# A change to a kernel

A Trainium2 kernel in raw Bass for eight cores. Each change is traced through the code before it is run; then its result is given, and at the end why.

## The inputs

From the reference program:

~~~python
kernel_name = 'mk_recurrent_d2_jaxref_1024_1cded3'
~~~

The reference program's inputs, by name, type and shape, before any split over the cores:

~~~text
L0_attn_x: float32 [8, 2048, 1024]
L0_attn_Wq: float32 [16, 64, 1024]
L0_attn_bq: float32 [16, 64]
L0_attn_Wk: float32 [16, 64, 1024]
L0_attn_bk: float32 [16, 64]
L0_attn_Wv: float32 [16, 64, 1024]
L0_attn_bv: float32 [16, 64]
L0_ffn_w_gate: float32 [2816, 1024]
L0_ffn_w_up: float32 [2816, 1024]
L0_ffn_w_down: float32 [1024, 2816]
L1_attn_norm_w: float32 [1024]
L1_attn_A_w: float32 [1024, 1024]
L1_attn_A_b: float32 [1024]
L1_attn_B_w: float32 [1024, 1024]
L1_attn_C_w: float32 [1024, 1024]
L1_attn_D_w: float32 [1024, 1024]
L1_attn_out_w: float32 [1024, 1024]
L1_attn_out_b: float32 [1024]
L1_ffn_norm_weight: float32 [1024]
L1_ffn_gate_w: float32 [8, 1024]
L1_ffn_w1: float32 [8, 2048, 1024]
L1_ffn_b1: float32 [8, 2048]
L1_ffn_w2: float32 [8, 1024, 2048]
L1_ffn_b2: float32 [8, 1024]
~~~

## The kernel

This version passes the check below. Parts that the changes do not touch are left out, as marked.

~~~python
import numpy as np
import ml_dtypes
import concourse.bass as bass
import concourse.mybir as mybir
from concourse.bass_types import AP
from concourse.bass_utils import run_bass_kernel_spmd
F32 = mybir.dt.float32
BF16 = mybir.dt.bfloat16
I32 = mybir.dt.int32
U16 = mybir.dt.uint16
AF = mybir.ActivationFunctionType
ALU = mybir.AluOpType
AX = mybir.AxisListType
B, S, D = 8, 2048, 1024
NT = S // 128
ND = D // 128
H, HD = 16, 64
NP = H // 2
FFN_I = 2816
MOE_H = 2048
NE = 8
class _NullInst:
    def then_inc(self, *a, **k):
        return self
class _NullEng:
    def __getattr__(self, name):
        def f(*a, **k):
            return _NullInst()
        return f
class Ctr:
    def __init__(self, handle):
        self.h = handle
        self.v = 0
    def bump(self, n=1):
        self.v += n
        return self.v
# ... lines 37 to 39 left out
        self.which = which
# ... lines 41 to 53 left out
        def _(e):
            narrative(Prog("sync", e, sems))
        @block.gpsimd
        def _(e):
            narrative(Prog("gpsimd", e, sems))
        @block.tensor
        def _(e):
            narrative(Prog("tensor", e, sems))
        @block.vector
        def _(e):
            narrative(Prog("vector", e, sems))
        @block.scalar
        def _(e):
            narrative(Prog("scalar", e, sems))
def alloc_sems(nc, names):
    return {n: nc.semaphore(n).__enter__() for n in names}
SEM_NAMES = ["sx0", "sx1", "sw0", "sw1", "sw2", "sw3", "gw0", "gw1", "gw2",
             "gw3", "gpd", "sac", "sb2", "ted", "ved", "sed", "std0", "std1",
             "stx0", "stx1", "pod", "scs", "zfs", "tal"]
SEM_GROUPS = {"rings": 8, "wfs": 3, "xts": 8, "xrs": 3, "b2s": 2, "oss": 2, "gas": 4,
              "fin": 4, "xld": 4, "xtr": 4, "rowl": 3, "qbo": 3, "wqk": 2,
              "wvl": 1, "cst": 2, "sot": 2, "wdt": 1, "sld": 1, "xml": 1, "x1o": 1,
              "nwl": 1, "zst": 1, "tst": 1, "zld": 4, "wfl": 4, "owl": 2, "x2l": 4}
SEM_NAMES += [f"{g}{i}" for g, n in SEM_GROUPS.items() for i in range(n)]
class _NSWrap:
    def __init__(self, nc, pfx):
        self._nc = nc
        self._pfx = pfx
    def alloc_sbuf_tensor(self, name, shape, dtype, **kw):
        return self._nc.alloc_sbuf_tensor(self._pfx + name, shape, dtype, **kw)
    def alloc_sbuf_tensor_at(self, name, shape, dtype, **kw):
        return self._nc.alloc_sbuf_tensor_at(self._pfx + name, shape, dtype, **kw)
    def __getattr__(self, a):
        return getattr(self._nc, a)
def phase_barrier(p):
    ctrs = [getattr(p, n) for n in SEM_NAMES]
    for eng in (p.te, p.ve, p.se, p.gp, p.sy):
        for c in ctrs:
            if c.v > 0:
                eng.wait_ge(c.h, c.v)
def strided_ap(t, offset, dims):
    base = t[:].ap[0]
    return AP(t[:].tensor, t[:].offset + offset, [list(base)] + [list(d) for d in dims])
def done_by(inst, ctr, n=1):
    inst.then_inc(ctr.h, n)
    return (ctr, ctr.bump(n))
def after(eng, *tokens):
    for t in tokens:
        if t is not None:
            eng.wait_ge(t[0].h, t[1])
def make_shared(nc, base):
    at = [(base + 31) // 32 * 32]
    sh = {}
    for name, rows, cols, dtype, size in (
            ("ident", 128, 128, BF16, 2), ("identf", 128, 128, F32, 4),
            ("maskd", 128, 128, BF16, 2), ("ones", 128, 128, BF16, 2),
            ("tri", 128, 128, BF16, 2), ("bqs", 128, 8, F32, 4), ("bks", 128, 8, F32, 4),
            ("rs", 128, 8, F32, 4), ("bst", 128, 48, F32, 4), ("mv", 128, 2 * NT, F32, 4),
            ("rstd", 128, NT, F32, 4), ("c0", 128, NT, F32, 4), ("kon", 128, 8, F32, 4),
            ("bm", 128, 64, F32, 4), ("rc", 128, 64, F32, 4),
            ("mv1", 128, 2 * NT, F32, 4), ("rstd1", 128, NT, F32, 4),
            ("c01", 128, NT, F32, 4), ("rq", 128, NT, F32, 4), ("nn", 128, 8, F32, 4),
            ("cf", 128, 8, F32, 4), ("b1s", 128, 128, F32, 4), ("abs", 128, 8, F32, 4),
            ("nwa", 128, 8, F32, 4), ("nw2a", 128, 8, F32, 4),
            ("gwf", 128, ND * NE, F32, 4), ("gws", 128, ND * NE, BF16, 2),
            ("rcs", 128, 2 * NE, F32, 4), ("zcol", 128, 1, F32, 4),
            ("wt1", 128, NT, F32, 4), ("wt2", 128, NT, F32, 4), ("ps1", 128, NT, I32, 4),
            ("ps2", 128, NT, I32, 4), ("cnt", 128, 1, F32, 4), ("flag", 128, 1, I32, 4)):
        sh[name] = nc.alloc_sbuf_tensor_at("s_" + name, [rows, cols], dtype, offset=at[0])
        at[0] += (cols * size + 31) // 32 * 32
    return sh, at[0]
def make_l0(nc, dram, pq, sh, wa, pfx="a_"):
    x_h = dram["x"]
    s_h = dram["s0"]
    x1_h = dram["x1"]
    gu_h = dram["wgu"]
    wd_h = dram["wd_flat"]
    wp_h = dram["wd_pre"]
    wp_ = wp_h.ap()
    wd2 = AP(wp_.tensor, wp_.offset, [[FFN_I, D], [1, FFN_I]])
    KB = 1024
    def place(name, shape, dtype, off):
        return nc.alloc_sbuf_tensor_at(pfx + name, shape, dtype, offset=off)
    ident, identf, maskd, ones = sh["ident"], sh["identf"], sh["maskd"], sh["ones"]
    bqs, bks, rs, bst = sh["bqs"], sh["bks"], sh["rs"], sh["bst"]
    mv, rstd, c0, kon = sh["mv"], sh["rstd"], sh["c0"], sh["kon"]
    bm, rc = sh["bm"], sh["rc"]
    mv1, rstd1, c01, rq, nn, cf = (sh["mv1"], sh["rstd1"], sh["c01"], sh["rq"], sh["nn"],
                                   sh["cf"])
    xa = wa + 88 * KB
    ta = xa + 44 * KB
# ... lines 145 to 172 left out
    nw2b = place("nw2b", [128, D], F32, ma + 16 * KB)
    zb = place("zb", [128, D], BF16, ma + 20 * KB)
    tb = place("tb", [128, D], BF16, ma + 22 * KB)
    assert ma + 24 * KB <= ua + 64, (ma + 24 * KB, ua)
    SL = [(s * 512, min(512, FFN_I - s * 512)) for s in range(6)]
    UNITS = [("d", u, 0, 0) for u in range(22)]
# ... lines 179 to 182 left out
    NU = len(UNITS)
    def blocks(ap):
        return ap.rearrange("p (n w) -> p n w", w=16)
    def spread(ap):
        return AP(ap.tensor, ap.offset, [list(ap.ap[0]), list(ap.ap[1]), [0, 16]])
    def pair(t, off, stride, n, w):
        b = t[:]
        return AP(b.tensor, b.offset + off, [list(b.ap[0]), [stride, n], [1, w]])
    def narrative(p, layer1):
        V, A, T, G, Y = p.ve, p.se, p.te, p.gp, p.sy
        given = {}
        nxt = layer1(p, given)
        k_xl, k_xn, k_xT, k_xfree = {}, {}, {}, {}
        def load_x(i):
            after(Y, k_xn.get(i - 4))
            k_xl[i] = done_by(Y.dma_start(out=xt[i % 4][:],
                                          in_=x_h.ap()[i * 128:(i + 1) * 128, :]),
                              p.xld[i % 4], 16)
# ... lines 201 to 205 left out
        def load_wqk(hp, free=None):
            after(G, free)
            k_wqk[hp] = done_by(G.dma_start(
                out=wqk[hp % 2][:], in_=dram["wqk_t"].ap()[hp]), p.wqk[hp % 2], 16)
        def load_wv(g, free=None):
            after(G, free)
            k_wv[g] = done_by(G.dma_start(out=wv[:], in_=dram["wv_t"].ap()[g]),
                              p.wvl0, 16)
# ... lines 214 to 227 left out
        def stats(i):
# ... lines 229 to 243 left out
            k = done_by(G.tensor_tensor(c_, c_, kon[:, 4:5], ALU.mult), p.pod)
            after(A, k, k_xT.get(i - 4))
            k_xn[i] = done_by(A.activation(xnb[i % 4][:], xt[i % 4][:], AF.Identity,
                                           bias=c_, scale=r_), p.sed)
            after(Y, k_xn[i])
            k_xT[i] = done_by(Y.dma_start_transpose(
                out=xnT[:].rearrange("p (j s) -> p j s", j=ND)[:, :, i * 128:(i + 1) * 128],
                in_=xnb[i % 4][:]), p.xtr[i % 4], 16)
# ... lines 252 to 254 left out
        def load_row(u):
            if u >= NU:
                return
            kind, s, gu, r = UNITS[u]
            if kind == "d":
                src = wd_h.ap()[s * 128:(s + 1) * 128, :]
            elif kind == "x":
                src = x_h.ap()[0:128, :]
            else:
                r0 = gu * FFN_I + s * 512 + r * 128
                src = gu_h.ap()[r0:r0 + 128, :]
            after(Y, k_rfree.get(u - 3))
            k_rl[u] = done_by(Y.dma_start(out=row[u % 3][:], in_=src), p.rowl[u % 3], 16)
        def quant(t, q, nb, k_in, k_qb):
# ... lines 269 to 272 left out
            V.drain()
            yield 1.3
            V.tensor_scalar(b_, b_, 2.0 ** 66 / 6.0, 1e-12 * 2.0 ** 66, ALU.mult, ALU.max)
            V.drain()
            V.reciprocal(r_, b_)
            V.drain()
            yield 0.9
            V.scalar_tensor_tensor(blocks(t), blocks(t), 2.0 ** -60, spread(r_),
                                   ALU.mult, ALU.mult)
            V.drain()
            yield 1.35
            q16 = q.bitcast(U16)
            hi = t.bitcast(U16).rearrange("p (n two) -> p n two", two=2)[:, :, 1]
# ... lines 286 to 289 left out
            V.drain()
            yield 1.2
            k_done = done_by(V.scalar_tensor_tensor(
                blocks(q), blocks(q), 2.0 ** 60, spread(b_), ALU.mult, ALU.mult), p.ved)
            V.drain()
            yield 1.35
            return k_read, k_done
        k_wd = []
# ... lines 298 to 301 left out
        def weights():
            for u, (kind, s, gu, r) in enumerate(UNITS):
                n = nq[0]
                nq[0] += 1
                q = qb[n % 3]
                if u + 1 < NU and UNITS[u + 1][0] == "x":
                    x_ = row[(u + 1) % 3]
                    after(A, k_rl[u + 1])
                    k_xin[0] = done_by(A.activation(x_[:], x_[:], AF.Identity,
                                                    bias=c0[:, 0:1], scale=rstd[:, 0:1]),
                                       p.sed)
                k_rfree[u], k = yield from quant(row[u % 3][:], q[:], 64,
                                                 k_xin[0] if kind == "x" else k_rl[u],
                                                 k_qfree.get(n - 3))
# ... lines 316 to 338 left out
        def misc():
            n = nm[0]
            nm[0] += 1
            return 6 + n % 2
# ... lines 343 to 388 left out
        def quarter0(n):
            yield from proj_qk(0, n, 0)
            yield from proj_qk(0, n, 1)
            for i in range(4 * n, 4 * n + 4):
                yield from proj_v(0, i)
# ... lines 394 to 413 left out
        STEPS = [(hp, qt, kc) for hp in range(NP) for qt in range(4)
                 for kc in range(4 * qt + 4)]
        NS = len(STEPS)
        def shape(n):
            hp, qt, kc = STEPS[n]
            c = max(0, kc - 4 * qt) * 128
            return c, 512 - c
# ... lines 421 to 439 left out
        def expo(n):
            c, w = shape(n)
            after(A, k_S[n])
            k_ex[n] = done_by(A.activation(
                pair(ex[n % 3], c, 512, 2, w), pair(pq[2 * (n % 2)], c, 512, 2, w),
                AF.Exp), p.sed)
# ... lines 446 to 458 left out
        def sums_out(u, n):
            after(A, k_av[n], k_tr.get(u - 1))
            A.activation(sT[:, 0:512], pq[4][0:65, :], AF.Identity)
            k_sT[u] = done_by(A.activation(sT[:, 512:1024], pq[5][0:65, :], AF.Identity),
                              p.sed)
# ... lines 464 to 490 left out
        FW = [96 + 64 + 33] + [97] * 5 + [64, 0]
        wt = [0.35 + shape(n)[1] / 512 for n in range(NS)]
        WST = sum(wt[0:40])
# ... lines 494 to 507 left out
        def work(cost):
            spent[1] += cost
            while wleft[0] and spent[0] < spent[1]:
                c = next(wgen, None)
                if c is None:
                    wleft[0] = False
                else:
                    spent[0] += c
# ... lines 516 to 521 left out
        def filler(cost, until=None):
            fcost[1] += cost
            while fleft[0] and (fcost[0] < fcost[1] or (until and not until())):
                c = next(fill, None)
                if c is None:
                    fleft[0] = False
                else:
                    fcost[0] += c
        pend = []
        def step(n, look):
# ... lines 532 to 564 left out
            if pend and pend[0][1] <= n:
                while busy[0] and next(fill, None):
                    pass
                tail(pend.pop(0)[0])
# ... lines 569 to 585 left out
        def load_xr(t):
            if t >= NT:
                return
            r_ = row[(X1 + t) % 3]
            after(Y, k_rfree.get(X1 + t - 3))
            k_xr[t] = done_by(Y.dma_start(out=r_[:], in_=x_h.ap()[t * 128:(t + 1) * 128, :]),
                              p.rowl[(X1 + t) % 3], 16)
        def norm_x(t):
            if t >= NT:
                return
            r_ = row[(X1 + t) % 3]
            after(A, k_xr[t])
            k_xin[t] = done_by(A.activation(r_[:], r_[:], AF.Identity,
                                            bias=c0[:, t:t + 1], scale=rstd[:, t:t + 1]),
                               p.sed)
        k_gu, k_h, k_hT, k_dn, k_g, k_mx, k_x1, k_sl, k_xm = ({} for _ in range(9))
        def quant_x(t):
            n = nq[0]
            nq[0] += 1
            k_rfree[X1 + t], k = yield from quant(row[(X1 + t) % 3][:], qb[n % 3][:], 64,
                                                  k_xin[t], k_qfree.get(n - 3))
            after(Y, k, k_gu.get((t - 2, 5)))
            k_xq[t] = k_qfree[n] = done_by(Y.dma_start_transpose(
                out=xqT[t % 2][:].rearrange("p (j c) -> p j c", j=ND), in_=qb[n % 3][:]),
                p.qbo[n % 3], 16)
            load_xr(t + 3)
        PC = [(0, 1024), (1024, 1024), (2048, 768)]
        def quant_h(t, i):
            n = nq[0]
            nq[0] += 1
            o, w = PC[i]
            k_hq[t, i], k = yield from quant(hh[:, o:o + w], qb[n % 3][:, 0:w], w // 16,
                                             None, k_qfree.get(n - 3))
            after(Y, k, k_dn.get(t - 2))
            k_hT[t, i] = k_qfree[n] = done_by(Y.dma_start_transpose(
                out=hqT[t % 2][:, o:o + w].rearrange("p (j c) -> p j c", c=128),
                in_=qb[n % 3][:, 0:w]), p.qbo[n % 3], 16)
        k_hq = {}
        def gate_up(t, s):
            h0, hw = SL[s]
            b = 2 * ((6 * t + s) % 3)
            prev = (t, s - 3) if s >= 3 else (t - 1, s + 3)
            after(T, k_h.get(prev), k_xq[t])
            if t == 0:
                after(T, *k_ws[s])
                after(T, k_sT[31], k_so[31])
            for gu in range(2):
                o = s * 8192 + gu * ND * hw
                for j in range(ND):
                    inst = T.matmul(pq[b + gu][:, 0:hw], xqT[t % 2][:, j * 128:(j + 1) * 128],
                                    wgu[:, o + j * hw:o + (j + 1) * hw],
                                    start=(j == 0), stop=(j == ND - 1))
            k_gu[t, s] = done_by(inst, p.ted)
            h_ = hh[:, h0:h0 + hw]
            after(A, k_gu[t, s], k_hq.get((t - 1, s // 2)))
            k = done_by(A.activation(h_, pq[b][:, 0:hw], AF.Silu), p.sed)
            after(V, k)
            k_h[t, s] = done_by(V.tensor_tensor(h_, h_, pq[b + 1][:, 0:hw], ALU.mult), p.ved)
            V.drain()
        def down(t, half):
            b = 6 + half
            after(T, k_g.get((t - 1, half)), *(k_hT[t, i] for i in range(3)))
            if t == 0:
                after(T, k_wdT[-1], k_so[31])
            for j in range(22):
                inst = T.matmul(pq[b][:], hqT[t % 2][:, j * 128:(j + 1) * 128],
                                wdT[:, j * D + half * 512:j * D + (half + 1) * 512],
                                start=(j == 0), stop=(j == 21))
            k_dn[t] = done_by(inst, p.ted)
            after(A, k_dn[t], k_x1.get(t - 1), k_xr1.get(t - 1))
            k_g[t, half] = done_by(A.activation(gg[:, half * 512:(half + 1) * 512],
                                                pq[b][:], AF.Silu), p.sed)
        def load_sx(t):
            after(Y, k_mx.get(t - 1))
            if t == 0:
                after(Y, k_st[30], k_st[31], k_gu[0, 0])
                done_by(Y.dma_start(
                    out=nw2b[:], in_=dram["normw2_row"].ap().partition_broadcast(128)),
                    p.nwl0, 16)
            k_sl[t] = done_by(Y.dma_start(out=st[:],
                                          in_=s_h.ap()[t * 128:(t + 1) * 128, :]),
                              p.sld0, 16)
            k_xm[t] = done_by(Y.dma_start(out=xm[:],
                                          in_=x_h.ap()[t * 128:(t + 1) * 128, :]),
                              p.xml0, 16)
        k_cf, k_zs, k_xf, k_ts, k_xr1 = {}, {}, {}, {}, {}
        def mix(t):
            after(V, k_g[t, 0], k_g[t, 1], k_sl[t], k_xm[t])
            V.tensor_tensor(gg[:], gg[:], st[:], ALU.mult)
            V.drain()
            k_mx[t] = done_by(V.tensor_tensor(gg[:], gg[:], xm[:], ALU.add), p.ved)
            V.drain()
            after(Y, k_mx[t])
            k_x1[t] = given["x1", t] = done_by(Y.dma_start(
                out=x1_h.ap()[t * 128:(t + 1) * 128, :], in_=gg[:]), p.x1o0, 16)
            V.bn_stats(bst[:, 0:6], gg[:, 0:512])
            V.bn_stats(bst[:, 6:12], gg[:, 512:1024])
            V.drain()
            k = done_by(V.bn_aggr(mv1[:, 2 * t:2 * t + 2], bst[:, 0:12]), p.ved)
            V.drain()
            mean, var = mv1[:, 2 * t:2 * t + 1], mv1[:, 2 * t + 1:2 * t + 2]
            r_, c_, q_ = rstd1[:, t:t + 1], c01[:, t:t + 1], rq[:, t:t + 1]
            one2 = [list(nn[:].ap[0]), [0, 2]]
            after(G, k, k_kon, k_xr1.get(t - 1))
            k = done_by(G.tensor_tensor(r_, var, kon[:, 0:1], ALU.add), p.pod)
            after(G, k)
            k = done_by(G.tensor_tensor(r_, r_, kon[:, 2:3], ALU.pow), p.pod)
            after(G, k)
            G.tensor_tensor(c_, mean, r_, ALU.mult)
            k = done_by(G.tensor_tensor(nn[:, 4:5], var, r_, ALU.mult), p.pod)
            after(G, k)
            G.tensor_tensor(c_, c_, kon[:, 4:5], ALU.mult)
            k = done_by(G.tensor_tensor(nn[:, 4:5], nn[:, 4:5], r_, ALU.mult), p.pod)
            after(G, k)
            rr = AP(nn[:].tensor, nn[:].offset + 4, one2)
            k = done_by(G.tensor_tensor(nn[:, 0:2], rr, kon[:, 0:2], ALU.add), p.pod)
            after(G, k)
            k = done_by(G.tensor_tensor(nn[:, 2:4], nn[:, 0:2], kon[:, 2:4], ALU.pow), p.pod)
            after(G, k)
            G.tensor_tensor(cf[:, 0:2],
                            AP(r_.tensor, r_.offset, [list(r_.ap[0]), [0, 2]]), nn[:, 2:4], ALU.mult)
            k_cf[t] = done_by(G.tensor_tensor(cf[:, 2:4],
                                              AP(c_.tensor, c_.offset, [list(c_.ap[0]), [0, 2]]),
                                              nn[:, 2:4], ALU.mult), p.pod)
            k = done_by(G.tensor_tensor(q_, nn[:, 0:1], nn[:, 2:3], ALU.mult), p.pod)
            after(G, k)
            given["rq"] = done_by(G.tensor_tensor(q_, q_, nn[:, 3:4], ALU.mult), p.pod)
        def rows(t):
            after(A, k_cf[t], k_zs.get(t - 1))
            k = done_by(A.activation(zb[:], gg[:], AF.Identity, bias=cf[:, 2:3],
                                     scale=cf[:, 0:1]), p.sed)
            after(Y, k)
            k_zs[t] = given["z", t] = done_by(Y.dma_start(
                out=dram["z"].ap()[t * 128:(t + 1) * 128, :], in_=zb[:]), p.zst0, 16)
            after(A, k_xf.get(t - 1))
            k_xr1[t] = done_by(A.activation(xr[:], gg[:], AF.Identity, bias=cf[:, 3:4],
                                            scale=cf[:, 1:2]), p.sed)
            given["rows", t] = k_xr1[t]
        def token_rows(t):
            after(V, k_xr1[t], k_ts.get(t - 1))
            if t == 0:
                after(V, (p.nwl0, 16))
            k_xf[t] = done_by(V.tensor_tensor(tb[:], xr[:], nw2b[:], ALU.mult), p.ved)
            after(Y, k_xf[t])
            k_ts[t] = given["t", t] = done_by(Y.dma_start(
                out=dram["t"].ap()[t * 128:(t + 1) * 128, :], in_=tb[:]), p.tst0, 16)
        def run(gen):
            for _ in gen:
                pass
        def part(gen, cost):
            while cost > 0:
                c = next(gen, None)
                if c is None:
                    return
                cost -= c
        for t in range(1, 4):
            load_xr(t)
        norm_x(1)
        next(nxt)
        for t in range(NT):
            end = t == NT - 1
            gate_up(t, 0)
            if t >= 1:
                run(quant_h(t - 1, 2))
            if t >= 2:
                rows(t - 2)
            gate_up(t, 1)
            given["gu", 1] = k_gu[t, 1]
            if t >= 2:
                token_rows(t - 2)
            if end:
                next(nxt)
            if t + 1 < NT:
                run(quant_x(t + 1))
                norm_x(t + 2)
            gate_up(t, 2)
            given["gu", 2] = k_gu[t, 2]
            if end:
                next(nxt)
            run(quant_h(t, 0))
            gate_up(t, 3)
            given["gu", 3], given["h", 3] = k_gu[t, 3], k_h[t, 3]
            g1 = quant_h(t, 1)
            part(g1, 3.0)
            if t >= 1:
                down(t - 1, 0)
            gate_up(t, 4)
            given["h", 4] = k_h[t, 4]
            run(g1)
            if end:
                next(nxt)
            if t >= 1:
                down(t - 1, 1)
            gate_up(t, 5)
            if t >= 1:
                mix(t - 1)
            load_sx(t)
            if 1 <= t < (SLOTS // 128 + 3) // 4:
                next(nxt)
        run(quant_h(NT - 1, 2))
        rows(NT - 2)
        next(nxt)
        token_rows(NT - 2)
        down(NT - 1, 0)
        down(NT - 1, 1)
        given["dn"] = k_dn[NT - 1]
        given["g"] = k_g[NT - 1, 1]
        mix(NT - 1)
        rows(NT - 1)
        token_rows(NT - 1)
        for _ in nxt:
            pass
    return narrative
def _emit_layernorm(p, xn_out, xtile, stt, eps=1e-5, out2=None):
    p.ve.bn_stats(stt[:, 0:6], xtile[:, 0:512])
    p.ve.bn_stats(stt[:, 6:12], xtile[:, 512:1024])
    p.ve.drain()
    p.ve.bn_aggr(stt[:, 12:14], stt[:, 0:12])
    p.ve.drain()
    p.ve.tensor_scalar(stt[:, 14:15], stt[:, 13:14], eps, None, ALU.add) \
# ... lines 806 to 824 left out
def make_l1_attn(nc, dram, pq, pfx="c_"):
# ... lines 826 to 835 left out
    xt = [nc.alloc_sbuf_tensor(f"xt{i}", [128, D], F32) for i in range(2)]
    xn1t = [nc.alloc_sbuf_tensor(f"xn1t{i}", [128, D], F32) for i in range(2)]
    xn2b = [nc.alloc_sbuf_tensor(f"xn2b{i}", [128, D], BF16) for i in range(2)]
    tmp = nc.alloc_sbuf_tensor("tmp", [128, D], F32)
    xn2T = nc.alloc_sbuf_tensor("xn2T", [128, ND * S], BF16)
    hT = nc.alloc_sbuf_tensor("hT", [128, ND * S], BF16)
    wsl = [nc.alloc_sbuf_tensor(f"wsl{i}", [128, 4 * ND * 128], BF16) for i in range(2)]
    owT = nc.alloc_sbuf_tensor("owT", [128, ND * D], BF16)
    ab_sb = nc.alloc_sbuf_tensor("ab_sb", [128, 8], F32)
    nwb = nc.alloc_sbuf_tensor("nwb", [128, D], F32)
    obb = nc.alloc_sbuf_tensor("obb", [128, D], F32)
    nwr = nc.alloc_sbuf_tensor("nwr", [1, D], BF16)
    obr = nc.alloc_sbuf_tensor("obr", [1, D], BF16)
    onesb = nc.alloc_sbuf_tensor("onesb", [1, 128], BF16)
    ident = nc.alloc_sbuf_tensor("ident_s", [128, 128], BF16)
    stats = nc.alloc_sbuf_tensor("stats", [128, 32], F32)
    ga = nc.alloc_sbuf_tensor("ga", [128, S], F32)
    gb_ = nc.alloc_sbuf_tensor("gb_", [128, S], F32)
    gc = nc.alloc_sbuf_tensor("gc", [128, S], F32)
    gd = nc.alloc_sbuf_tensor("gd", [128, S], F32)
    hs_ = nc.alloc_sbuf_tensor("hs_", [128, S], F32)
    zcol = nc.alloc_sbuf_tensor("zcol", [128, 1], F32)
    s1t = [nc.alloc_sbuf_tensor(f"s1t{i}", [128, D], F32) for i in range(2)]
    def narrative(p):
# ... lines 860 to 967 left out
        for nk in range(ND):
# ... lines 969 to 981 left out
            for w in range(4):
                for ch in range(4):
                    bank = pq[(w * 4 + ch) % 2]
                    if not (nk == 0 and w == 0 and ch < 2):
                        p.te.wait_ge(p.sed.h, se_ev[(w * 4 + ch - 2) % 100]
                                     if False else se_gprev2)
                    for j in range(ND):
# ... lines 989 to 1076 left out
def make_l1_ffn(nc, dram, pq, pfx="d_"):
# ... lines 1078 to 1090 left out
    xt = [nc.alloc_sbuf_tensor(f"xt{i}", [128, D], F32) for i in range(2)]
    tmp = nc.alloc_sbuf_tensor("tmp", [128, D], F32)
    tb = [nc.alloc_sbuf_tensor(f"tb{i}", [128, D], BF16) for i in range(2)]
    tT = nc.alloc_sbuf_tensor("tT", [128, ND * S], BF16)
    acc = nc.alloc_sbuf_tensor("acc", [128, NT * D], F32)
    hTh = nc.alloc_sbuf_tensor("hTh", [128, NHC2 * 512], BF16)
    w1e = nc.alloc_sbuf_tensor("w1e", [128, ND * MOE_H], BF16)
    w2e = nc.alloc_sbuf_tensor("w2e", [128, NHC2 * D], BF16)
    gwTs = nc.alloc_sbuf_tensor("gwTs", [128, ND * NE], BF16)
    b1s = nc.alloc_sbuf_tensor("b1s", [128, 128], F32)
    b2r = nc.alloc_sbuf_tensor("b2r", [1, D], BF16)
    b2b = nc.alloc_sbuf_tensor("b2b", [128, D], F32)
    nwb = nc.alloc_sbuf_tensor("nwb", [128, D], F32)
    nwr = nc.alloc_sbuf_tensor("nwr", [1, D], BF16)
    onesb = nc.alloc_sbuf_tensor("onesb", [1, 128], BF16)
    ident = nc.alloc_sbuf_tensor("ident_s", [128, 128], BF16)
    stats = nc.alloc_sbuf_tensor("stats", [128, 32], F32)
    gl = nc.alloc_sbuf_tensor("gl", [128, NT * NE], F32)
    comb = nc.alloc_sbuf_tensor("comb", [128, NT * NE], F32)
    gsc = nc.alloc_sbuf_tensor("gsc", [128, 16], F32)
# ... lines 1111 to 1405 left out
            p.gp.dma_start(out=o_h.ap()[tc * 128:(tc + 1) * 128, :],
                           in_=otb[sl][:]).then_inc(stg[sl].h, 16)
            stg[sl].bump(16)
        p.sy.wait_ge(p.gw2.h, p.gw2.v)
        p.sy.wait_ge(p.gw3.h, p.gw3.v)
        p.sy.wait_ge(p.std0.h, p.std0.v)
        p.sy.wait_ge(p.std1.h, p.std1.v)
    return narrative
CAP = 640
NBLK = CAP // 128
SLOTS = NE * CAP
HALF = CAP // 2
K0 = 3
def make_l1(nc, dram, pq, sh, wa, pfx="e_"):
    x_h = dram["x1"]
    z_h = dram["z"]
    t_h = dram["t"]
    w_h = dram["wabcd_t"]
    o_h = dram["out"]
    xs_h = dram["xs"]
    os_h = dram["os"]
    w1_h = dram["w1T"]
    w2_h = dram["w2T"]
    b2_h = dram["b2_row"]
    KB = 1024
    def place(name, shape, dtype, off):
        return nc.alloc_sbuf_tensor_at(pfx + name, shape, dtype, offset=off)
    tri, ones, b1s, abs_ = sh["tri"], sh["ones"], sh["b1s"], sh["abs"]
    nwa, nw2a, gwf, gws = sh["nwa"], sh["nw2a"], sh["gwf"], sh["gws"]
    rcs, zcol, rstd, c0, rq = sh["rcs"], sh["zcol"], sh["rstd1"], sh["c01"], sh["rq"]
    wt1, wt2, ps1, ps2 = sh["wt1"], sh["wt2"], sh["ps1"], sh["ps2"]
    cnt, flag = sh["cnt"], sh["flag"]
    W8 = NT * NE
    zT = place("zT", [128, ND * S], BF16, wa)
    wf = [place(f"wf{i}", [128, D], F32, wa + (32 + 4 * i) * KB) for i in range(4)]
    wb = [place(f"wb{i}", [128, 4 * D], BF16, wa + (48 + 8 * i) * KB) for i in range(2)]
    gt = {}
    for k, n in enumerate("abcd"):
        gt[n] = [place(f"g{n}{i}", [128, 512], F32, wa + (64 + 4 * k + 2 * i) * KB)
                 for i in range(2)]
    hT = place("hT", [128, ND * S], BF16, wa + 80 * KB)
    ring = [place(f"ring{i}", [128, 4096], BF16, wa + (112 + 8 * i) * KB) for i in range(8)]
    tall = place("tall", [128, NT * D], BF16, wa + 144 * KB)
    hTe = place("hTe", [128, 16 * CAP], BF16, wa + 176 * KB)
    xTe = [place(f"xTe{i}", [128, ND * CAP], BF16, wa + (96 - 32 * i) * KB) for i in range(2)]
    b2b = [place("b2b0", [128, D], F32, wa + 74 * KB),
# ... lines 1452 to 1463 left out
    def temp(name, cols, dtype, nbytes):
        t = place(name, [128, cols], dtype, tmp[0])
        tmp[0] += nbytes
        return t
# ... lines 1468 to 1476 left out
    def b3(t, n, w):
        b = t[:]
        return AP(b.tensor, b.offset, [list(b.ap[0]), [1, n], [0, w]])
    def r3(t):
        return t[:].rearrange("p (t e) -> p t e", e=NE)
    def rc3(k):
        b = rcs[:]
        return AP(b.tensor, b.offset + k * NE, [list(b.ap[0]), [0, NT], [1, NE]])
    def two_banks(b):
        x = pq[b]
        return AP(x.tensor, x.offset, [list(x.ap[0]), [512, 2], [1, HALF]])
    def narrative(p, l0):
        V, A, T, G, Y = p.ve, p.se, p.te, p.gp, p.sy
# ... lines 1490 to 1494 left out
        V.memset(zcol[:], 0.0)
        yield
        after(V, k_con)
        k_gw = done_by(V.tensor_tensor(
            gws[:].rearrange("p (j e) -> p j e", e=NE),
            gwf[:].rearrange("p (j e) -> p j e", e=NE), b3(nw2a, ND, NE), ALU.mult), p.ved)
        after(A, k_zero)
        xs_rows = xs_h.ap().rearrange("(p r) d -> p r d", p=128)
        zr = zero[:]
        for r in range(0, SLOTS // 128, 4):
            n = min(4, SLOTS // 128 - r)
            k_fill = done_by(A.dma_start(
                out=xs_rows[:, r:r + n, :],
                in_=AP(zr.tensor, zr.offset, [list(zr.ap[0]), [0, n], [1, D]])), p.zfs, 16)
            yield
        k_zT = {}
        for g in range(3):
            after(Y, l0["z", 4 * g + 3], l0["gu", 1])
            k_zT[g] = done_by(Y.dma_start_transpose(
                out=zT[:].rearrange("p (j s) -> p j s", j=ND)[:, :, g * 512:(g + 1) * 512],
                in_=z_h.ap()[g * 512:(g + 1) * 512, :]), p.zld[g], 16)
        yield
        k_wf, k_wm = {}, {}
        k_w, ab_free = {}, {}
        def load_w(nk, free=None):
            for w in range(4):
                after(Y, k_wm.get((nk - 1, w)), free)
                k_wf[nk, w] = done_by(Y.dma_start(out=wf[w][:], in_=w_h.ap()[nk, w]),
                                      p.wfl[w], 16)
        def scale_w(nk, w):
            after(V, k_wf[nk, w])
            if w == 0:
                after(V, ab_free.get(nk - 2))
            k_w[nk] = k_wm[nk, w] = done_by(V.tensor_tensor(
                wb[nk % 2][:, w * D:(w + 1) * D].rearrange("p (j n) -> p j n", j=ND),
                wf[w][:].rearrange("p (j n) -> p j n", j=ND), b3(nwa, ND, 128),
                ALU.mult), p.ved)
        load_w(0, l0["gu", 2])
        yield
        after(V, l0["gu", 3])
        for w in range(4):
            scale_w(0, w)
        yield
        k_bank = {b: l0["h", 3 + b // 2] for b in range(4)}
        k_g = {n: {} for n in "abcd"}
        n_ch = [0]
        k_hT = {}
        carry = {}
        def chunk(nk, ch):
            w_ = wb[nk % 2]
            r = n_ch[0] % 2
            n_ch[0] += 1
            for n, w in (("d", 3), ("b", 1), ("a", 0), ("c", 2)):
                b = "dbac".index(n)
                bank = pq[b]
                after(T, k_bank.get(b), k_w[nk])
                if nk == 0:
                    after(T, k_zT[ch])
                for j in range(ND):
                    inst = T.matmul(bank[:], w_[:, w * D + j * 128:w * D + (j + 1) * 128],
                                    zT[:, j * S + ch * 512:j * S + (ch + 1) * 512],
                                    start=(j == 0), stop=(j == ND - 1))
                k_mm = done_by(inst, p.ted)
                g_ = gt[n][r]
                if n == "b":
                    after(V, k_mm, k_g["d"][r])
                    k_bank[b] = k_g["b"][r] = done_by(V.tensor_tensor(
                        g_[:], bank[:], gt["d"][r][:], ALU.mult), p.ved)
                    V.drain()
                    continue
                if n == "d":
                    after(A, k_mm, k_g["b"].get(r))
                    inst = A.activation(g_[:], bank[:], AF.Sigmoid)
                elif n == "a":
                    after(A, k_mm, k_hT.get(r))
                    inst = A.activation(g_[:], bank[:], AF.Sigmoid, bias=abs_[:, nk:nk + 1])
                else:
                    after(A, k_mm, k_hT.get(r))
                    inst = A.activation(g_[:], bank[:], AF.Sigmoid)
                k_bank[b] = k_g[n][r] = done_by(inst, p.sed)
                if n == "a":
                    after(V, k_g["a"][r])
                    init = zcol[:] if ch == 0 else carry[0]
                    V.tensor_tensor_scan(gt["b"][r][:], gt["a"][r][:], gt["b"][r][:],
                                         init, ALU.mult, ALU.add)
                    carry[0] = gt["b"][r][:, 511:512]
                    V.drain()
                elif n == "c":
                    after(V, k_g["c"][r])
                    k_hT[r] = done_by(V.tensor_tensor(
                        hT[:, nk * S + ch * 512:nk * S + (ch + 1) * 512],
                        gt["c"][r][:], gt["b"][r][:], ALU.mult), p.ved)
            ab_free[nk] = k_mm
        chunk(0, 0)
        load_w(1)
        yield
        for i in range(12, NT):
            after(Y, l0["z", i])
            k_zT[3] = done_by(Y.dma_start_transpose(
                out=zT[:].rearrange("p (j s) -> p j s", j=ND)[:, :, i * 128:(i + 1) * 128],
                in_=z_h.ap()[i * 128:(i + 1) * 128, :]), p.zld3, 16)
        after(Y, l0["t", NT - 1], l0["x1", NT - 1])
        k_tall = done_by(Y.dma_start(
            out=tall[:].rearrange("p (t d) -> p t d", d=D),
            in_=t_h.ap().rearrange("(t p) d -> p t d", p=128)), p.tal, 16)
        piece_tok, piece_free = {}, {}
        piece_next = [0]
        def load_piece():
            k = piece_next[0]
            if k >= 8 * NE:
                return
            piece_next[0] += 1
            e, i = k // 8, k % 8
            if k >= 8:
                after(G, piece_free[k - 8])
            if i < 4:
                d_ = ring[i][:].rearrange("p (j h) -> p j h", j=ND)
                s_ = w1_h.ap()[e].rearrange("(j p) h -> p j h", p=128) \
                    [:, :, i * 512:(i + 1) * 512]
            else:
                q = i - 4
                d_ = ring[i][:].rearrange("p (j d) -> p j d", j=4)
                s_ = w2_h.ap()[e].rearrange("(j p) d -> p j d", p=128) \
                    [:, 4 * q:4 * q + 4, :]
            piece_tok[k] = done_by(G.dma_start(out=d_, in_=s_), p.rings[k % 8], 16)
        after(G, l0["dn"])
        for i in range(4):
            load_piece()
        for ch in range(1, 4):
            chunk(0, ch)
            scale_w(1, ch - 1)
        scale_w(1, 3)
        lgp = pq[6]
        after(T, l0["g"], k_gw)
        for tc in range(NT):
            for j in range(ND):
                inst = T.matmul(lgp[:, tc * NE:(tc + 1) * NE],
                                zT[:, j * S + tc * 128:j * S + (tc + 1) * 128],
                                gws[:, j * NE:(j + 1) * NE],
                                start=(j == 0), stop=(j == ND - 1))
        k_lg = done_by(inst, p.ted)
        def top(src, one, best):
            V.tensor_reduce(best[:], r3(src), axis=AX.X, op=ALU.max)
            V.drain()
            V.tensor_tensor(r3(rk), r3(src), b3(best, NT, NE), ALU.is_equal)
            V.drain()
            V.tensor_tensor(r3(rk), r3(rk), rc3(0), ALU.mult)
            V.drain()
            V.tensor_reduce(mx[:], r3(rk), axis=AX.X, op=ALU.max)
            V.drain()
            V.tensor_tensor(r3(one), rc3(0), b3(mx, NT, NE), ALU.is_equal)
            V.drain()
        load_w(2)
        chunk(1, 0)
        after(V, k_lg, l0["rq"])
        V.tensor_tensor(r3(lg), lgp[:, 0:W8].rearrange("p (t e) -> p t e", e=NE),
                        b3(rq, NT, NE), ALU.mult)
        V.drain()
        top(lg, oh1, m1)
        V.scalar_tensor_tensor(ta[:], oh1[:], -1e30, lg[:], ALU.mult, ALU.add)
        V.drain()
        top(ta, oh2, m2)
        k_m = done_by(V.tensor_tensor(msk[:], oh1[:], oh2[:], ALU.add), p.ved)
        k_d = done_by(V.tensor_tensor(m1[:], m1[:], m2[:], ALU.subtract), p.ved)
        after(A, k_d)
        A.activation(wt1[:], m1[:], AF.Sigmoid)
        k_wt = done_by(A.activation(wt2[:], m1[:], AF.Sigmoid, scale=-1.0), p.sed)
# ... lines 1662 to 1693 left out
        for tc in range(NT):
            for ps in (ps1, ps2):
                k_sc = done_by(G.indirect_dma_start(
                    out=xs_h.ap(), out_offset=bass.IndirectOffsetOnAxis(ps[:, tc:tc + 1], 0),
                    in_=tall[:, tc * D:(tc + 1) * D], in_offset=None,
                    bounds_check=last_slot, oob_is_err=False), p.scs, 16)
        for w in range(2):
            scale_w(2, w)
        for ch in range(2, 4):
            chunk(1, ch)
            scale_w(2, ch)
        for nk in range(2, K0):
            load_w(nk + 1)
            for ch in range(4):
                chunk(nk, ch)
                scale_w(nk + 1, ch)
        k_first = k_hT[(n_ch[0] - 1) % 2]
        k_wfree = k_wm[K0, 3]
        k_xT, k_mm1 = {}, {}
        def load_xT(e):
            if e < NE:
                after(Y, k_mm1.get(e - 2), k_sc if e == 0 else None,
                      k_first if e < 2 else None)
                k_xT[e] = done_by(Y.dma_start_transpose(
                    out=xTe[e % 2][:].rearrange("p (j c) -> p j c", j=ND),
                    in_=xs_h.ap()[e * CAP:(e + 1) * CAP, :]), p.xrs[e % 2], 16)
        k_b2, b2_free = {}, {}
        def load_b2(e):
            after(Y, b2_free.get(e - 2), k_first if e < 2 else None)
            k_b2[e] = done_by(Y.dma_start(
                out=b2b[e % 2][:],
                in_=b2_h.ap()[:, e * D:(e + 1) * D].partition_broadcast(128)),
                p.b2s[e % 2], 16)
        load_b2(0)
        load_xT(0)
        after(G, k_sc)
        for i in range(4):
            load_piece()
        k_h, k_mm2, k_o = {}, {}, {}
        ost_n = [0]
        for e in range(NE):
            if e + 1 < NE:
                load_b2(e + 1)
            load_xT(e + 1)
            after(T, k_xT[e])
            for hc in range(16):
                b = (hc % 2) * 2
                if hc % 4 == 0:
# ... lines 1742 to 1787 left out
                    out=os_h.ap()[s0:s0 + 128, :], in_=o_[:]), p.oss[ost_n[0] % 2], 16)
                ost_n[0] += 1
            b2_free[e] = k_mm2[b]
            for q in range(4):
                piece_free[e * 8 + 4 + q] = k_mm
            for q in range(4):
                load_piece()
        k_moe = k_mm
        k_oall = [k_o[ost_n[0] - 2], k_o[ost_n[0] - 1]]
        k_gy, gb_free, k_xg = {}, {}, {}
        def gather_pair(tc):
            r = tc % 2
            after(Y, k_moe if tc == 0 else None)
            k_xg[tc] = done_by(Y.dma_start(
                out=gy[:, tc * D:(tc + 1) * D], in_=x_h.ap()[tc * 128:(tc + 1) * 128, :]),
                p.xts[tc % 8], 16)
            after(G, *(k_oall if tc == 0 else ()))
            after(G, gb_free.get(tc - 2))
            ks = []
            for n, (ps, buf) in enumerate(((ps1, gb0), (ps2, gb1))):
                ks.append(done_by(G.indirect_dma_start(
                    out=buf[r][:], out_offset=None, in_=os_h.ap(),
                    in_offset=bass.IndirectOffsetOnAxis(ps[:, tc:tc + 1], 0),
                    bounds_check=last_slot, oob_is_err=False), p.gas[2 * r + n], 16))
            return ks
        def gate_tile(tc, ks):
            r = tc % 2
            g_ = gy[:, tc * D:(tc + 1) * D]
            after(A, k_xg[tc])
            k = done_by(A.activation(g_, g_, AF.Identity, bias=c0[:, tc:tc + 1],
                                     scale=rstd[:, tc:tc + 1]), p.sed)
            after(V, k, *ks)
            V.scalar_tensor_tensor(g_, gb0[r][:], wt1[:, tc:tc + 1], g_,
                                   ALU.mult, ALU.add)
            V.drain()
            k_gy[tc] = gb_free[tc] = done_by(V.scalar_tensor_tensor(
                g_, gb1[r][:], wt2[:, tc:tc + 1], g_, ALU.mult, ALU.add), p.ved)
        k_pair = {}
        load_w(K0 + 1, k_oall[0])
        after(Y, k_oall[1])
        for tc in range(2):
            k_pair[tc] = gather_pair(tc)
        seen = [0]
        def gate_step():
            seen[0] += 1
            tc = seen[0] - 3
            if 0 <= tc < NT:
                gate_tile(tc, k_pair[tc])
                if tc + 2 < NT:
                    k_pair[tc + 2] = gather_pair(tc + 2)
        k_ow = {}
        def load_ow(i, free):
            after(G, *free)
            k_ow[i] = done_by(G.dma_start(
                out=ow[i][:].rearrange("p (j n) -> p j n", j=4),
                in_=dram["outwT"].ap()[i * 512:(i + 1) * 512, :]
                .rearrange("(j p) n -> p j n", p=128)), p.owl[i], 16)
        for nk in range(K0, ND):
            if K0 < nk < ND - 1:
                load_w(nk + 1)
            for ch in range(4):
                chunk(nk, ch)
                if nk + 1 < ND:
                    scale_w(nk + 1, ch)
                gate_step()
            if nk == ND - 2:
# ... lines 1854 to 1859 left out
        def load_x(tc):
            if tc < NT:
                after(Y, k_ab if tc % 4 >= 2 else None, k_moe, b2_free[NE - 1],
                      k_x2f.get(tc - 4))
                k_x2[tc] = done_by(Y.dma_start(
                    out=xt2[tc % 4][:], in_=x_h.ap()[tc * 128:(tc + 1) * 128, :]),
                    p.x2l[tc % 4], 16)
# ... lines 1867 to 1870 left out
        for tc in range(NT):
# ... lines 1872 to 1882 left out
            g_ = gy[:, tc * D:(tc + 1) * D]
            after(A, k_gy[tc])
            k_s = done_by(A.activation(g_, g_, AF.Silu), p.sed)
            for half in range(2):
# ... lines 1887 to 1910 left out
_EXT_INPUTS = [
# ... lines 1912 to 1922 left out
_INTERNALS = [("s0", [S, D]), ("x1", [S, D]), ("xn1", [S, D]), ("s1", [S, D]),
              ("os", [SLOTS, D])]
_INTERNALS_BF = [("wd_pre", [FFN_I, D]), ("xs", [SLOTS, D]), ("z", [S, D]), ("t", [S, D])]
def build_fused():
    nc = bass.Bass("TRN2", target_bir_lowering=False)
    dram = {}
    for n, sh in _EXT_INPUTS:
        dram[n] = nc.dram_tensor(n, sh, F32, kind="ExternalInput")
    for n, sh in _INTERNALS:
        dram[n] = nc.dram_tensor(n, sh, F32, kind="Internal")
    for n, sh in _INTERNALS_BF:
        dram[n] = nc.dram_tensor(n, sh, BF16, kind="Internal")
    dram["out"] = nc.dram_tensor("out", [S, D], F32, kind="ExternalOutput")
    psum = nc.alloc_psum_tensor("psum", [128, 4096], F32)
    pq = [psum[:, 512 * i:512 * (i + 1)] for i in range(8)]
    sems = alloc_sems(nc, SEM_NAMES)
    base = nc.sbuf_base
    sh, wa = make_shared(nc, base)
    narrA = make_l0(nc, dram, pq, sh, wa)
    narrE = make_l1(nc, dram, pq, sh, wa)
    nc.sbuf_base = base
    narrC = make_l1_attn(nc, dram, pq)
    nc.sbuf_base = base
    narrD = make_l1_ffn(nc, dram, pq)
    def narrative(p):
        narrA(p, narrE)
        with p.eng.If(p.eng.value_load(sh["flag"][0:1, 0:1])):
            phase_barrier(p)
            narrC(p)
            phase_barrier(p)
            narrD(p)
# ... lines 1954 to 2026 left out
def kernel(**inputs):
    shared, x = _prep_inputs(inputs)
    nc = build_fused()
    maps = [dict(shared, x=np.ascontiguousarray(x[b])) for b in range(B)]
    res = run_bass_kernel_spmd(nc, maps, core_ids=list(range(B)))
    return np.stack([r["out"] for r in res.results])
~~~

## The check

Each version is built for the chip and then run in the instruction-level simulator with its race detector on. The run must end, and the outputs must be finite and agree with the reference within bounds. A version can fail by a data race, a semaphore race, a deadlock, NaN or inf, wrong values, a read of memory that it has not written, or a refusal by the build. The simulator fills memory that was never written with NaN and refuses most reads of bytes that still belong to an earlier tile.

## Change 1, to the kernel above

~~~diff
--- before.py
+++ after.py
@@ -121,7 +121,9 @@
             ("ps2", 128, NT, I32, 4), ("cnt", 128, 1, F32, 4), ("flag", 128, 1, I32, 4)):
         sh[name] = nc.alloc_sbuf_tensor_at("s_" + name, [rows, cols], dtype, offset=at[0])
         at[0] += (cols * size + 31) // 32 * 32
-    return sh, at[0]
+    wa = at[0]
+    sh["zT"] = nc.alloc_sbuf_tensor_at("s_zT", [128, ND * S], BF16, offset=wa)
+    return sh, wa
 def make_l0(nc, dram, pq, sh, wa, pfx="a_"):
     x_h = dram["x"]
     s_h = dram["s0"]
@@ -715,8 +717,15 @@
             k = done_by(A.activation(zb[:], gg[:], AF.Identity, bias=cf[:, 2:3],
                                      scale=cf[:, 0:1]), p.sed)
             after(Y, k)
-            k_zs[t] = given["z", t] = done_by(Y.dma_start(
-                out=dram["z"].ap()[t * 128:(t + 1) * 128, :], in_=zb[:]), p.zst0, 16)
+            if t < NT - 3:
+                k_zs[t] = done_by(Y.dma_start(
+                    out=dram["z"].ap()[t * 128:(t + 1) * 128, :], in_=zb[:]), p.zst0, 16)
+            else:
+                after(Y, k_gu[NT - 1, 1])
+                k_zs[t] = done_by(Y.dma_start_transpose(
+                    out=sh["zT"][:].rearrange("p (j s) -> p j s", j=ND)
+                    [:, :, t * 128:(t + 1) * 128], in_=zb[:]), p.zst0, 16)
+            given["z", t] = k_zs[t]
             after(A, k_xf.get(t - 1))
             k_xr1[t] = done_by(A.activation(xr[:], gg[:], AF.Identity, bias=cf[:, 3:4],
                                             scale=cf[:, 1:2]), p.sed)
@@ -745,16 +754,14 @@
         for t in range(NT):
             end = t == NT - 1
             gate_up(t, 0)
+            if t >= 2:
+                mix(t - 2)
             if t >= 1:
-                run(quant_h(t - 1, 2))
-            if t >= 2:
-                rows(t - 2)
+                load_sx(t - 1)
             gate_up(t, 1)
             given["gu", 1] = k_gu[t, 1]
             if t >= 2:
-                token_rows(t - 2)
-            if end:
-                next(nxt)
+                rows(t - 2)
             if t + 1 < NT:
                 run(quant_x(t + 1))
                 norm_x(t + 2)
@@ -762,7 +769,11 @@
             given["gu", 2] = k_gu[t, 2]
             if end:
                 next(nxt)
+            if t >= 2:
+                token_rows(t - 2)
             run(quant_h(t, 0))
+            if end:
+                next(nxt)
             gate_up(t, 3)
             given["gu", 3], given["h", 3] = k_gu[t, 3], k_h[t, 3]
             g1 = quant_h(t, 1)
@@ -777,19 +788,18 @@
             if t >= 1:
                 down(t - 1, 1)
             gate_up(t, 5)
-            if t >= 1:
-                mix(t - 1)
-            load_sx(t)
+            run(quant_h(t, 2))
             if 1 <= t < (SLOTS // 128 + 3) // 4:
                 next(nxt)
-        run(quant_h(NT - 1, 2))
+        mix(NT - 2)
+        load_sx(NT - 1)
+        next(nxt)
         rows(NT - 2)
-        next(nxt)
-        token_rows(NT - 2)
         down(NT - 1, 0)
         down(NT - 1, 1)
         given["dn"] = k_dn[NT - 1]
         given["g"] = k_g[NT - 1, 1]
+        token_rows(NT - 2)
         mix(NT - 1)
         rows(NT - 1)
         token_rows(NT - 1)
@@ -1415,7 +1425,7 @@
 NBLK = CAP // 128
 SLOTS = NE * CAP
 HALF = CAP // 2
-K0 = 3
+K0 = 4
 def make_l1(nc, dram, pq, sh, wa, pfx="e_"):
     x_h = dram["x1"]
     z_h = dram["z"]
@@ -1436,7 +1446,7 @@
     wt1, wt2, ps1, ps2 = sh["wt1"], sh["wt2"], sh["ps1"], sh["ps2"]
     cnt, flag = sh["cnt"], sh["flag"]
     W8 = NT * NE
-    zT = place("zT", [128, ND * S], BF16, wa)
+    zT = sh["zT"]
     wf = [place(f"wf{i}", [128, D], F32, wa + (32 + 4 * i) * KB) for i in range(4)]
     wb = [place(f"wb{i}", [128, 4 * D], BF16, wa + (48 + 8 * i) * KB) for i in range(2)]
     gt = {}
@@ -1507,13 +1517,6 @@
                 out=xs_rows[:, r:r + n, :],
                 in_=AP(zr.tensor, zr.offset, [list(zr.ap[0]), [0, n], [1, D]])), p.zfs, 16)
             yield
-        k_zT = {}
-        for g in range(3):
-            after(Y, l0["z", 4 * g + 3], l0["gu", 1])
-            k_zT[g] = done_by(Y.dma_start_transpose(
-                out=zT[:].rearrange("p (j s) -> p j s", j=ND)[:, :, g * 512:(g + 1) * 512],
-                in_=z_h.ap()[g * 512:(g + 1) * 512, :]), p.zld[g], 16)
-        yield
         k_wf, k_wm = {}, {}
         k_w, ab_free = {}, {}
         def load_w(nk, free=None):
@@ -1529,8 +1532,17 @@
                 wb[nk % 2][:, w * D:(w + 1) * D].rearrange("p (j n) -> p j n", j=ND),
                 wf[w][:].rearrange("p (j n) -> p j n", j=ND), b3(nwa, ND, 128),
                 ALU.mult), p.ved)
+        k_zT = {}
+        def load_z(g):
+            after(Y, l0["z", 4 * g + 3], l0["gu", 1])
+            k_zT[g] = done_by(Y.dma_start_transpose(
+                out=zT[:].rearrange("p (j s) -> p j s", j=ND)[:, :, g * 512:(g + 1) * 512],
+                in_=z_h.ap()[g * 512:(g + 1) * 512, :]), p.zld[g], 16)
         load_w(0, l0["gu", 2])
         yield
+        load_z(0)
+        yield
+        load_z(1)
         after(V, l0["gu", 3])
         for w in range(4):
             scale_w(0, w)
@@ -1549,7 +1561,7 @@
                 bank = pq[b]
                 after(T, k_bank.get(b), k_w[nk])
                 if nk == 0:
-                    after(T, k_zT[ch])
+                    after(T, k_zT[ch], k_z12 if ch == 3 else None)
                 for j in range(ND):
                     inst = T.matmul(bank[:], w_[:, w * D + j * 128:w * D + (j + 1) * 128],
                                     zT[:, j * S + ch * 512:j * S + (ch + 1) * 512],
@@ -1585,14 +1597,15 @@
                         hT[:, nk * S + ch * 512:nk * S + (ch + 1) * 512],
                         gt["c"][r][:], gt["b"][r][:], ALU.mult), p.ved)
             ab_free[nk] = k_mm
+        load_z(2)
+        after(Y, l0["z", 12])
+        k_z12 = done_by(Y.dma_start_transpose(
+            out=zT[:].rearrange("p (j s) -> p j s", j=ND)[:, :, 1536:1664],
+            in_=z_h.ap()[1536:1664, :]), p.zld3, 16)
         chunk(0, 0)
         load_w(1)
         yield
-        for i in range(12, NT):
-            after(Y, l0["z", i])
-            k_zT[3] = done_by(Y.dma_start_transpose(
-                out=zT[:].rearrange("p (j s) -> p j s", j=ND)[:, :, i * 128:(i + 1) * 128],
-                in_=z_h.ap()[i * 128:(i + 1) * 128, :]), p.zld3, 16)
+        k_zT[3] = l0["z", NT - 1]
         after(Y, l0["t", NT - 1], l0["x1", NT - 1])
         k_tall = done_by(Y.dma_start(
             out=tall[:].rearrange("p (t d) -> p t d", d=D),
@@ -1617,7 +1630,7 @@
                 s_ = w2_h.ap()[e].rearrange("(j p) d -> p j d", p=128) \
                     [:, 4 * q:4 * q + 4, :]
             piece_tok[k] = done_by(G.dma_start(out=d_, in_=s_), p.rings[k % 8], 16)
-        after(G, l0["dn"])
+        after(G, l0["dn"], k_zT[3])
         for i in range(4):
             load_piece()
         for ch in range(1, 4):
@@ -1646,7 +1659,7 @@
             V.drain()
         load_w(2)
         chunk(1, 0)
-        after(V, k_lg, l0["rq"])
+        after(V, k_lg, l0["rq"], l0["t", NT - 1])
         V.tensor_tensor(r3(lg), lgp[:, 0:W8].rearrange("p (t e) -> p t e", e=NE),
                         b3(rq, NT, NE), ALU.mult)
         V.drain()
@@ -1726,7 +1739,7 @@
                 p.b2s[e % 2], 16)
         load_b2(0)
         load_xT(0)
-        after(G, k_sc)
+        after(G, k_sc, k_xT[0])
         for i in range(4):
             load_piece()
         k_h, k_mm2, k_o = {}, {}, {}
~~~

### Trace

1. The diff in order.
- `make_shared`: returns the same `wa`; adds `sh["zT"]` (32 KiB bf16) at `wa`.
- `rows`: for t = 13, 14, 15 `zb` is transposed straight into `zT`, still on `zst0`.
- Main loop: `mix`, `load_sx`, `rows`, `token_rows`, `quant_h(t, 2)` and the `next(nxt)` calls move.
- Tail: `mix(14)`, `load_sx(15)`, `next`, `rows(14)`, `down(15)`, `token_rows(14)`.
- `K0` goes from 3 to 4.
- `make_l1`: `zT` becomes the shared tensor; `load_z` replaces the three early transposes; `k_z12` covers rows 1536 to 1663; `k_zT[3]` becomes `l0["z", 15]`.
- Added waits: G on `k_zT[3]`, V on `l0["t", 15]`, G on `k_xT[0]`.

2. Shared `zT`. Same address and size as the old `place("zT", ..., wa)`. Weight column offsets are `s * 8192` bf16, 16 KiB per slice, so `zT` covers slices 0 and 1 of `wgu`. The new transposes are preceded by `after(Y, k_gu[NT - 1, 1])`. The first is in `rows(13)` at t = 15, after `gate_up(15, 1)`, so that token exists. TensorE matmuls complete in order, so slice 0 is finished too.

3. Operand legality of `dma_start_transpose` from `zb`. The input is [128, 1024] bf16 in SBUF, the output is 8 blocks of 128 columns at a byte offset of 256·t, and the issuer is the sync queue. This is the shape already used by `k_xT` from `xnb`. The Trainium skill (DMA page) warns of two transposing streams in flight; every transpose printed here is issued by `Y`, so there is one stream.

4. Can two DMAs in flight meet one `zst0` wait? `rows(t)` has `after(A, k_cf[t], k_zs.get(t - 1))` before writing `zb`, and Y waits for that activation. DMA t therefore starts after DMA t-1 landed. The value 16·16 = 256 for t = 15 means all sixteen have landed, so `k_zT[3]` also covers 13 and 14.

5. Who writes each `zT` column? Groups 0 to 2 come from `load_z`, which waits on z 3, 7 and 11. Tile 12 goes through DRAM because 12 < 13, and `k_z12` waits for it. Tiles 13 to 15 are direct. `chunk(0, 3)` waits `k_zT[3]` and `k_z12`, and the logits matmuls follow on T. `k_z12` is bound before `chunk(0, 0)`. All columns are written before being read.

6. Generator trips. The first `next` stops after the `zcol` memset. The call before the main loop issues fill r = 0, and trips t = 1 to 9 issue fills r = 4 to 36. At t = 15, the call after `gate_up(15, 2)` issues `load_w(0, l0["gu", 2])`, whose token is set. The call after `quant_h(15, 0)` issues `load_z(0)`. The call after `gate_up(15, 4)` issues `load_z(1)` and the `scale_w` calls after `gu 3`. The tail call issues `load_z(2)`, the `k_z12` transpose, `chunk(0, 0)` and `load_w(1)`, with z 11 and z 12 set. The rest runs in the final `for`, where z 15 is set. No key read there is missing.

7. Moved `mix`. At trip t: `mix(t-2)`, `load_sx(t-1)`, `rows(t-2)`, `token_rows(t-2)`, then `down(t-1, ...)`.
- t = 2: `mix(0)` needs `k_sl[0]`, from `load_sx(0)` at t = 1, and `k_g[0, *]`, from `down(0)` at t = 1. Both are set.
- Middle, t = 8: `down(7)` waits `k_x1[6]` and `k_xr1[6]`, both emitted earlier in that trip. So `gg` is not overwritten under its readers. `mix(6)` waits `k_xr1[5]` before reusing `nn` and `cf`.
- Last: after the loop come `mix(14)`, `load_sx(15)` waiting `k_mx[14]`, `rows(14)`, then `down(15)` with both tokens of 14 present.

`xr`: `rows(14)` sees `k_xf[13]`, and `rows(15)` sees `k_xf[14]`, because `token_rows(14)` precedes it. `tb` is guarded by `k_ts`. The `nwl0` wait of `token_rows(0)` at t = 2 follows the load at t = 1.

8. Moved `quant_h(t, 2)`. It reads `hh` 2048 to 2815, slices 4 and 5, after `gate_up(t, 5)` on the same V queue with its drain. `gate_up(t+1, 4)` then waits `k_hq[t, 2]`. Its `hqT` write waits `k_dn[t-2]`, last set by half 1 in trip t-1. `down(t)` waits three `k_hT[t, i]`. The `qb` ring follows `nq`, and `k_qfree.get(n - 3)` exists in every case.

9. Can the new order deadlock? Each `after` names a token already created earlier in the one narrative, so waits point backwards only. No cycle can form.

10. Removed waits: Y no longer waits z 13 to 15 before `k_tall`. Does `tall` (144 to 176 KiB) cover `zb`? `zb` is placed at `ma + 20 * KB`, but the line that sets `ma` is left out. `wgu` takes 0 to 88 KiB and the next 44 KiB is the size of `wdT`. `ta` is at 132 KiB; `xqT` 4, `hqT` 11, `hh` 11, `row` 12 and `qb` 6 sum to 44 KiB, but the lines that place them are left out. `zb` is in a separate block with `tb`. That does not settle the overlap. Readers of the other buffers finish before `l0["t", 15]`, through `k_xr1[15]` and `down(15)`.

11. Added V wait on t 15. It orders `tb` reads before the routing temporaries; z 15 reaches V through `k_lg`. The G waits only delay loads, and both tokens exist.

12. `K0 = 4`, weights. The pre-loop runs nk = 2, 3 with `load_w(3)` and `load_w(4)`; `k_wm[4, 3]` is set. Afterwards `load_w(5)`, and the guard `K0 < nk < ND - 1` gives 6 and 7. All eight are loaded once. `hT` for nk 0 to 3 is 80 to 96 KiB, and `xTe[0]` starts at exactly 96 KiB, `xTe[1]` at 64 KiB behind `k_first`. Sixteen chunks rather than twelve keep the parity of `n_ch`.

13. `K0 = 4`, gating. `gate_step` handles `tc = seen[0] - 3`. Five passes gave 20 calls, reaching tile 15 at call 18. Four passes give 16 calls, reaching tile 13. The final loop reads `k_gy[tc]` up to 15. Are tiles 14 and 15 gated elsewhere? `k_pair[14]` and `k_pair[15]` do get issued, at tiles 12 and 13. Lines 1854 to 1859, 1867 to 1870 and 1872 to 1882 are left out, and a further `gate_step()` there would finish both tiles in time. If none exists, the lookup fails while the kernel is built. The printed lines cannot close this; a step counter kept apart from `nk`, and a layout with room for exactly four `hT` blocks, suit a `K0` meant to vary.

14. Weighing. The reordering, semaphores and `zT` coverage close on printed lines. Two points rest on unseen lines: `zb` against `tall`, and the last two gate tiles. The riskiest new access is the direct transpose into `wgu` slices 0 and 1, closed by `after(Y, k_gu[NT - 1, 1])`. The forecast is a pass, with the gate count as the main doubt.

Verdict before the run: it passes the check (chance of passing: 69 in 100).

### Result

The version failed with a semaphore race.

~~~text
SemaphoreRace: SP (I-1222) increments semaphore 140:xts5 from 16 to 32 and is not ordered after Activation (I-36573)'s wait for it >= 16, which can be met by SP (I-1206) (incremented it to 16) and also by this update: on hardware the wait may pass after either.
~~~

## Trying a fix

`xts5` serves the x loads of tiles 5 and 13. SP I-1206 is tile 5's load (to 16), SP I-1222 tile 13's (to 32), and Activation I-36573 holds `gate_tile(5)`'s wait `after(A, k_xg[tc])`. `gather_pair` waits on Y only at tile 0; the weight loads supplied the rest. With `K0 = 3`, `load_w(7)` waited for `k_wm[6, 3]`, computed on V after tile 8. `K0 = 4` leaves the same wait behind tile 4 only, while load 13 comes two chunks into nk = 7, with no later `load_w`. Slots 0 to 4 stay covered; 5, 6 and 7 do not. Each reuse needs the gating of tile tc - 8 finished. Waiting for it in `gather_pair` covers all slots, whatever `K0` is.

~~~diff
--- before.py
+++ after.py
@@ -1811,5 +1811,5 @@
         def gather_pair(tc):
             r = tc % 2
-            after(Y, k_moe if tc == 0 else None)
+            after(Y, k_moe if tc == 0 else None, k_gy.get(tc - 8))
             k_xg[tc] = done_by(Y.dma_start(
                 out=gy[:, tc * D:(tc + 1) * D], in_=x_h.ap()[tc * 128:(tc + 1) * 128, :]),
~~~

`k_gy[tc - 8]` follows V's wait for the activation, which follows A's wait on the same `xts` slot, so loads 8 to 15 come after every earlier use. The token exists, since `gather_pair(tc)` follows `gate_tile(tc - 2)`, so no cycle arises. No count or space changes. The build completed, so tiles 14 and 15 are likely gated in left-out lines. The remaining doubt is a second fault hidden behind this one, such as `zb` against `tall`. Chance of passing: 84 in 100.

The patched version passed the check.

The pass confirms the added wait; the patched version was not run on a chip. It cures the fault and keeps the change whole. Loads 13 to 15 may no longer run ahead of the gating of tiles 5 to 7. "Each reuse needs the gating of tile tc - 8 finished" is too strong: a wait for `k_xg[tc - 8]` would also do. The forecast guessed at left-out lines for tiles 14 and 15.

## Why change 1 failed

The rule that decides the case: an increment that a wait did not count is safe when it is ordered after the wait, or after the increments that the wait counted. Before the change no line of `gather_pair` gave that order. It was lent by the `k_wm` waits of `load_w`, which hold SP behind V and so behind the gate tiles.

The message reports that load 13's increment is not ordered after the wait for tile 5's; load 13 was not ordered after tile 5's increments either. The Trainium skill (DMA page) says that two DMAs in flight on one semaphore can let a wait pass early, so tile 5 could be read before it has landed. No run of this kernel on a chip is shown, and tile 5's long lead makes it unlikely here.

The trace in hindsight. Step 13 stopped short. It counted the `gate_step` calls for `K0 = 4` correctly (16 calls, last tile 13), but asked only whether every tile is gated. It noted that `k_pair[14]` and `k_pair[15]` are issued, and never looked at `p.xts[tc % 8]` inside `gather_pair`, the call that issues them, where each semaphore is reused eight tiles later.

Step 12 listed `load_w(5)`, then 6 and 7, as loaded once, and did not ask what SP waits those calls supplied to the gathers behind them. Setting the last `load_w` beside gathers 12 to 15 would have shown the gap.

Step 14's statement that the semaphores close on printed lines is therefore false; step 4 had asked about two DMAs in flight for `zst0` alone. Step 13's worry about tiles 14 and 15 is no fault: the final loop reads `k_gy[tc]` up to 15, and the patched version, which keeps `K0 = 4` and the same loop, builds and passes.

To carry over. When a constant moves work between loop passes, take each semaphore picked by an index modulo n and recount, for the issuing queue, which wait orders the reuse after the consumer's earlier wait or after the increments it counted. That wait may belong to an unrelated neighbouring load that the change moves away.
